# A change to a kernel

A Trainium2 kernel in Tile for eight cores. Each change is traced through the code before it is run; then its result is given, and at the end why.

## The inputs

From the reference program:

~~~python
kernel_name = 'mk_recurrent_d1_jaxref_r8_ba447c'
~~~

The reference program's inputs, by name, type and shape, before any split over the cores:

~~~text
L0_attn_x: bfloat16 [4, 1024, 128]
L0_attn_w_qkv: bfloat16 [128, 384]
L0_attn_b_qkv: bfloat16 [384]
L0_attn_w_out: bfloat16 [128, 128]
L0_attn_b_out: bfloat16 [128]
L0_ffn_gate_w: bfloat16 [16, 128]
L0_ffn_gate_bias: bfloat16 [16]
L0_ffn_Wg: bfloat16 [16, 64, 128]
L0_ffn_Wu: bfloat16 [16, 64, 128]
L0_ffn_Wd: bfloat16 [16, 128, 64]
L0_ffn_Ws_g: bfloat16 [128, 128]
L0_ffn_Ws_u: bfloat16 [128, 128]
L0_ffn_Ws_d: bfloat16 [128, 128]
~~~

## The kernel

This version passes the check below.

~~~python
from concourse import mybir, bass
BF = mybir.dt.bfloat16
F = mybir.dt.float32
I32 = mybir.dt.int32
AF = mybir.ActivationFunctionType
OP = mybir.AluOpType
AX = mybir.AxisListType
E = mybir.EngineType
NEG = -1.0e30
SCALE = 8 ** -0.5
BOUND = 60.0
def input_shard_spec():
    return {"L0_attn_x": (("core_a", "core_b"), None, None)}
def kernel(tc, ins, outs):
    nc = tc.nc
    with (
        tc.sbuf_pool(name="sb", bufs=1) as sb,
        tc.sbuf_pool(name="wk", bufs=3) as wk,
        tc.psum_pool(name="ps", bufs=1) as ps,
    ):
        with tc.manual_schedule():
            build(tc, nc, ins, outs[0], sb, wk, ps)
def build(tc, nc, ins, out, sb, wk, ps):
    V, S, G, T = nc.vector, nc.scalar, nc.gpsimd, nc.tensor
    def U(name, dt=F):
        return ps.tile([128, 2, 512 if dt is F else 1024], dt, name=name, tag="u", bufs=2)
    def P1(name, shape=(128, 512), dt=F):
        return ps.tile(list(shape), dt, name=name, tag="s", bufs=3)
    def mm(o, l, r, st, sp=True):
        return T.matmul(o, lhsT=l, rhs=r, start=st, stop=sp, skip_group_check=True)
    x = ins["L0_attn_x"]
    xs = sb.tile([128, 8, 128], BF, name="xs")
    xv = x[0].rearrange("(s p) d -> p s d", p=128)
    nc.sync.dma_start(out=xs[:, 0:2, :], in_=xv[:, 0:2, :])
    nc.scalar.dma_start(out=xs[:, 2:5, :], in_=xv[:, 2:5, :])
    nc.sync.dma_start(out=xs[:, 5:8, :], in_=xv[:, 5:8, :])
    S.preload_act_table_set("natural_log_exp_and_others")
    wqkv = sb.tile([128, 384], BF, name="wqkv")
    nc.scalar.dma_start(out=wqkv[:], in_=ins["L0_attn_w_qkv"][:, :])
    brow = sb.tile([1, 384], BF, name="brow")
    nc.sync.dma_start(out=brow[:], in_=ins["L0_attn_b_qkv"].rearrange("(o n) -> o n", o=1))
    gw = sb.tile([16, 128], BF, name="gw")
    nc.scalar.dma_start(out=gw[:], in_=ins["L0_ffn_gate_w"][:, :])
    wu = sb.tile([128, 8, 128], BF, name="wu")
    nc.sync.dma_start(out=wu[:], in_=ins["L0_ffn_Wu"].rearrange("e i h -> (e i) h").rearrange("(p r) h -> p r h", r=8))
    wg = sb.tile([128, 8, 128], BF, name="wg")
    nc.sync.dma_start(out=wg[:], in_=ins["L0_ffn_Wg"].rearrange("e i h -> (e i) h").rearrange("(p r) h -> p r h", r=8))
    wsh = sb.tile([128, 3, 128], BF, name="wsh")
    for i, k in enumerate(("L0_ffn_Ws_g", "L0_ffn_Ws_u", "L0_ffn_Ws_d")):
        nc.sync.dma_start(out=wsh[:, i, :], in_=ins[k][:, :])
    wd = sb.tile([128, 16, 64], BF, name="wd")
    nc.sync.dma_start(out=wd[:], in_=ins["L0_ffn_Wd"].rearrange("e h i -> h e i"))
    gb = sb.tile([128, 16], BF, name="gb")
    nc.sync.dma_start(out=gb[:], in_=ins["L0_ffn_gate_bias"].rearrange("(o n) -> o n", o=1).to_broadcast([128, 16]))
    wo = sb.tile([128, 128], BF, name="wo")
    nc.sync.dma_start(out=wo[0:96, :], in_=ins["L0_attn_w_out"][32:128, :])
    nc.sync.dma_start(out=wo[96:128, :], in_=ins["L0_attn_w_out"][0:32, :])
    bo = sb.tile([1, 128], BF, name="bo")
    nc.sync.dma_start(out=bo[:], in_=ins["L0_attn_b_out"].rearrange("(o n) -> o n", o=1))
    par_sp = nc.sync.snap(nc.sync.partition_id() % 2)
    xo = sb.tile([128, 2, 256], BF, name="xo")
    for jp in range(2):
        for jj in range(2):
            nc.sync.dma_start(out=xo[64 * jj : 64 * jj + 64, jp, :].rearrange("t (e d) -> t e d", e=2),
                              in_=x[0, bass.ds(par_sp * 128 + 512 * jp + 256 * jj, 128)].rearrange("(t e) d -> t e d", e=2))
    fill = sb.tile([128, 512], BF, name="fill")
    V.memset(fill[:], 0.0)
    ones = sb.tile([1, 128], BF, name="ones")
    V.memset(ones[:], 1.0)
    eps = sb.tile([128, 1], F, name="eps")
    V.memset(eps[:], 1e-5)
    par_v = nc.vector.snap(nc.vector.partition_id() % 2)
    vG = sb.tile([128, 8, 4, 9], BF, name="vG")
    V.memset(vG[:, :, :, 8:9], 1.0)
    vL = sb.tile([128, 8, 4, 25], BF, name="vL")
    V.memset(vL[:, :, :, 24:25], 1.0)
    gs8 = sb.tile([128, 4, 8], F, name="gs8")
    V.memset(gs8[:], NEG)
    idn = sb.tile([128, 128], BF, name="idn")
    G.memset(idn[:], 0.0)
    G.affine_select(out=idn[:], in_=idn[:], compare_op=OP.not_equal, fill=1.0, base=0, pattern=[[-1, 128]], channel_multiplier=1)
    xnT = sb.tile([128, 9 * 128], BF, name="xnT")
    G.memset(xnT[:, 0:128], 0.0)
    prow = sb.tile([1, 2, 4, 32], BF, name="prow")
    G.memset(prow[:], 0.0)
    c2 = sb.tile([1, 2], BF, name="c2")
    G.memset(c2[:, 0:1], NEG)
    G.memset(c2[:, 1:2], 0.0)
    for t, row in ((1, 27), (0, 9)):
        V.tensor_copy(prow[:, t, :, row : row + 1], c2[:, bass.ds(par_v, 1)].unsqueeze(1).to_broadcast([1, 4, 1]))
    wqk = sb.tile([128, 4, 4, 32], BF, name="wqk")
    G.memset(wqk[:], 0.0)
    bqk = sb.tile([1, 4, 4, 32], BF, name="bqk")
    G.memset(bqk[:], 0.0)
    G.memset(bqk[:, 0, :, 9:10], 1.0)
    G.memset(bqk[:, 1, :, 8:9], 1.0)
    G.memset(bqk[:, 2, :, 27:28], 1.0)
    G.memset(bqk[:, 3, :, 24:27], 1.0)
    wq, wk_, wv_ = wqkv[:, 0:128], wqkv[:, 128:256], wqkv[:, 256:384]
    bq, bk, bv = brow[:, 0:128], brow[:, 128:256], brow[:, 256:384]
    rm4 = sb.tile([128, 3, 4], F, name="rm4")
    G.memset(rm4[:], 1.0)
    G.affine_select(out=rm4[:], in_=rm4[:], compare_op=OP.is_ge, fill=0.0, base=0, pattern=[[-8, 3], [-32, 4]], channel_multiplier=1)
    G.affine_select(out=rm4[:], in_=rm4[:], compare_op=OP.is_ge, fill=0.0, base=7, pattern=[[8, 3], [32, 4]], channel_multiplier=-1)
    G.affine_select(out=rm4[:], in_=rm4[:], compare_op=OP.not_equal, fill=1.0, base=-24, pattern=[[-1, 3], [-32, 4]], channel_multiplier=1)
    G.affine_select(out=rm4[:], in_=rm4[:], compare_op=OP.not_equal, fill=1.0, base=-27, pattern=[[0, 3], [-32, 4]], channel_multiplier=1)
    rmask = sb.tile([128, 3], F, name="rmask")
    for i, src in ((1, wk_), (0, wq)):
        G.tensor_copy(wqk[:, 2 + i, :, 0:24], src[:, 32:128].rearrange("p (a d) -> p a d", a=4))
        G.tensor_copy(wqk[:, i, :, 0:8], src[:, 0:32].rearrange("p (a d) -> p a d", a=4))
    for i, src in ((0, bq), (1, bk)):
        G.tensor_copy(bqk[:, i, :, 0:8], src[:, 0:32].rearrange("p (a d) -> p a d", a=4))
        G.tensor_copy(bqk[:, 2 + i, :, 0:24], src[:, 32:128].rearrange("p (a d) -> p a d", a=4))
    w4 = wqk[:].rearrange("p t a c -> p t (a c)")
    b4 = bqk[:].rearrange("p t a c -> p t (a c)")
    pr = prow[:].rearrange("p t a c -> p t (a c)")
    maskL = sb.tile([128, 32], BF, name="maskL")
    G.memset(maskL[:], 0.0)
    for h in range(2):
        sl = maskL[64 * h : 64 * h + 64, :]
        G.affine_select(out=sl, in_=sl, compare_op=OP.is_ge, fill=NEG, base=0, pattern=[[-1, 32]], channel_multiplier=1)
        G.affine_select(out=sl, in_=sl, compare_op=OP.is_ge, fill=NEG, base=32, pattern=[[1, 32]], channel_multiplier=-1)
    hblk = sb.tile([128, 16], F, name="hblk")
    G.memset(hblk[:], 1.0)
    G.affine_select(out=hblk[:], in_=hblk[:], compare_op=OP.is_ge, fill=0.0, base=0, pattern=[[-8, 16]], channel_multiplier=1)
    G.affine_select(out=hblk[:], in_=hblk[:], compare_op=OP.is_ge, fill=0.0, base=7, pattern=[[8, 16]], channel_multiplier=-1)
    maskD = sb.tile([128, 128], BF, name="maskD")
    G.memset(maskD[:], 0.0)
    G.affine_select(out=maskD[:], in_=maskD[:], compare_op=OP.is_ge, fill=NEG, base=0, pattern=[[1, 128]], channel_multiplier=-1)
    r3 = sb.tile([96, 3], F, name="r3")
    G.memset(r3[:], 1.0)
    G.affine_select(out=r3[:], in_=r3[:], compare_op=OP.is_ge, fill=0.0, base=0, pattern=[[-32, 3]], channel_multiplier=1)
    G.affine_select(out=r3[:], in_=r3[:], compare_op=OP.is_ge, fill=0.0, base=31, pattern=[[32, 3]], channel_multiplier=-1)
    i3 = sb.tile([96, 32], BF, name="i3")
    G.tensor_tensor(i3[:], idn[0:96, 0:32], idn[0:96, 32:64], OP.add)
    G.tensor_tensor(i3[:], i3[:], idn[0:96, 64:96], OP.add)
    pg = ps.tile([128, 512], F, name="pg", tag="w", bufs=1)
    mm(pg[:], fill[:, 0:128], fill[:], True, False)
    def warm(n, cols=368):
        for i in range(n):
            mm(pg[:, 144 : 144 + cols], fill[:, 0:128], fill[:, 0:cols], False)
    warm(75, 70)
    bst = sb.tile([128, 8, 6], F, name="bst")
    mv = sb.tile([128, 8, 2], F, name="mv")
    lnv = sb.tile([128, 8], F, name="lnv")
    rstd = sb.tile([128, 8], F, name="rstd")
    nmr = sb.tile([128, 8], F, name="nmr")
    xn = sb.tile([128, 8, 128], BF, name="xn")
    tp = [P1(f"tp{h}", (128, 544), BF) for h in range(2)]
    wT = sb.tile([128, 3, 9, 128], BF, name="wT")
    wgT, wuT, wdT = wT[:, 0], wT[:, 1], wT[:, 2]
    gwT = sb.tile([128, 16], BF, name="gwT")
    bcol = sb.tile([128, 8], F, name="bcol")
    bab = sb.tile([128, 2], F, name="bab")
    bvc = sb.tile([128, 1], BF, name="bvc")
    def rs(h):
        r = slice(4 * h, 4 * h + 4)
        S.activation(lnv[:, r], mv[:, r, 1], AF.Ln, bias=eps[:, 0:1])
        S.activation(rstd[:, r], lnv[:, r], AF.Exp, scale=-0.5)
    def nrm_s(lo, hi):
        V.scalar_tensor_tensor(nmr[:, lo:hi], mv[:, lo:hi, 0], -1.0, rstd[:, lo:hi], OP.mult, OP.mult)
        for s in range(lo, hi):
            S.activation(xn[:, s, :], xs[:, s, :], AF.Identity, bias=nmr[:, s : s + 1], scale=rstd[:, s : s + 1])
    def nrm_v(s):
        V.tensor_scalar(xn[:, s, :], xs[:, s, :], mv[:, s, 0:1], rstd[:, s : s + 1], OP.subtract, OP.mult)
    for s in range(4):
        V.bn_stats(bst[:, s, :], xs[:, s, :])
    for s in range(4):
        V.bn_aggr(mv[:, s, :], bst[:, s, :])
    rs(0)
    for s in range(4, 8):
        V.bn_stats(bst[:, s, :], xs[:, s, :])
    for s in range(4, 8):
        V.bn_aggr(mv[:, s, :], bst[:, s, :])
    nrm_s(0, 1)
    rs(1)
    for s in range(1, 4):
        nrm_v(s)
    nrm_s(6, 7)
    T.transpose(tp[1][:, 512:528], gw[:], idn[0:16, 0:16])
    for s in range(4):
        T.transpose(tp[0][:, 128 * s : 128 * s + 128], xn[:, s, :], idn[:])
    nrm_v(4)
    nrm_v(5)
    nrm_v(7)
    V.tensor_copy(xnT[:, bass.ds((1 - par_v) * 128, 512)], tp[0][:, 0:512])
    misc = P1("misc")
    for i, row in enumerate([b4[:, t, :] for t in range(4)] + [bq, bk]):
        mm(misc[:, i : i + 1], row, ones[:, 0:1], i == 0)
    mm(misc[0:96, 6:7], bv[:, 32:128], ones[:, 0:1], False)
    mm(misc[96:128, 6:7], bv[:, 0:32], ones[:, 0:1], False)
    warm(1)
    for s in range(4, 8):
        T.transpose(tp[1][:, 128 * (s % 4) : 128 * (s % 4) + 128], xn[:, s, :], idn[:])
    warm(1)
    V.tensor_copy(xnT[:, bass.ds((1 - par_v) * 128 + 512, 512)], tp[1][:, 0:512])
    own = xnT[:, 128 : 128 + 1024].rearrange("p (j two t) -> p j two t", j=4, two=2)[:, :, 0, :]
    V.tensor_copy(bcol[:, 0:7], misc[:, 0:7])
    V.tensor_reduce(rmask[:], rm4[:], AX.X, OP.add)
    V.tensor_copy(gwT[:], tp[1][:, 512:528])
    qT = [sb.tile([128, 512], BF, name=f"qT{t}") for t in range(2)]
    kT = [sb.tile([128, 1024], BF, name=f"kT{t}") for t in range(2)]
    qL = sb.tile([128, 3, 512], BF, name="qL")
    bm = sb.tile([128, 4], F, name="bm")
    bmax = sb.tile([1, 1], F, name="bmax")
    flag = sb.tile([1, 1], I32, name="flag")
    lgv = misc[:, 64:128]
    def kproj(t):
        pk = U("pk")
        for hb in range(2):
            mm(pk[:, hb, :], w4[:, 2 * t + 1, :], xnT[:, 512 * hb : 512 * hb + 512], True, hb == 1)
        mm(pk[:, 0, 0:128], pr[:, t, :], ones[:], False)
        S.activation(kT[t][:], pk[:].rearrange("p b n -> p (b n)"), AF.Identity, bias=bcol[:, 2 * t + 1 : 2 * t + 2])
    def qproj(t):
        pq = P1("pq")
        mm(pq[:], w4[:, 2 * t, :], own, True)
        return pq
    e_ = sb.tile([128, 64], F, name="e_")
    na = sb.tile([128, 64], F, name="na")
    pc = [P1("pc0")]
    mm(pc[0][:], wk_, xnT[:, 0:512], True)
    pq1 = qproj(1)
    pc.append(U("pc1"))
    mm(pc[1][:, 0, :], wk_, xnT[:, 512:1024], True)
    S.activation(qT[1][:], pq1[:], AF.Identity, bias=bcol[:, 2:3])
    xnO = sb.tile([128, 512], BF, name="xnO")
    G.tensor_copy(xnO[:].rearrange("p (j t) -> p j t", j=4), own)
    for r in range(3):
        G.tensor_scalar(qL[:, r, :], qT[1][:], rmask[:, r : r + 1], 0.0, OP.mult, OP.add)
    V.tensor_reduce(bm[:, 0:1], pc[0][:], AX.X, OP.max, apply_absolute_value=True)
    V.tensor_reduce(bm[:, 3:4], pc[1][:, 0, :], AX.X, OP.max, apply_absolute_value=True)
    kproj(1)
    pcq = P1("pcq")
    mm(pcq[:], wq, own, True)
    for j in range(4):
        mm(lgv[:, 16 * j : 16 * j + 16], own[:, j, :], gwT[:], True)
    V.tensor_reduce(bm[:, 1:2], pcq[:], AX.X, OP.max, apply_absolute_value=True)
    V.scalar_tensor_tensor(bab[:], bcol[:, 4:6], -1.0, bcol[:, 4:6], OP.mult, OP.max)
    V.tensor_tensor(bm[:, 0:1], bm[:, 0:1], bm[:, 3:4], OP.max)
    V.tensor_tensor(bm[:, 0:1], bm[:, 0:1], bab[:, 1:2], OP.add)
    V.scalar_tensor_tensor(bm[:, 2:3], bm[:, 1:2], bab[:, 0:1], bm[:, 0:1], OP.add, OP.mult)
    kproj(0)
    mm(misc[0:1, 130:146], bm[:, 2:3], hblk[:], True)
    pq0 = qproj(0)
    V.tensor_copy(bvc[:], bcol[:, 6:7])
    V.tensor_reduce(bmax[:], misc[0:1, 130:146], AX.X, OP.max)
    V.tensor_scalar(flag[:], bmax[:], BOUND / SCALE, None, OP.is_lt)
    S.activation(qT[0][:], pq0[:], AF.Identity, bias=bcol[:, 0:1])
    S.activation(na[:], lgv, AF.Abs)
    S.activation(e_[:], na[:], AF.Exp, scale=-1.0)
    sc = sb.tile([128, 64], F, name="sc")
    rc = sb.tile([128, 64], F, name="rc")
    V.scalar_tensor_tensor(sc[:], lgv, 0.0, e_[:], OP.is_ge, OP.max)
    pw = U("pw")
    for g in (1, 0):
        for i in range(4):
            j, cp = (4 * g + i) // 2, i % 2
            for p2 in range(2):
                st = 128 * (2 * j + 1) + 64 * cp + 32 * p2 - 32
                mm(pw[64 * p2 : 64 * p2 + 64, g, 96 * i : 96 * i + 96], xnT[:, st : st + 64], wv_[:, 32:128], True)
    pv = P1("pv")
    for s in range(8):
        mm(pv[:, 32 * s : 32 * s + 32], xnT[:, 128 * s : 128 * s + 128], wv_[:, 0:32], True)
    for g in (1, 0):
        V.tensor_copy(vL[:, 4 * g : 4 * g + 4, :, 0:24].rearrange("p s a d -> p (s a) d"), pw[:, g, 0:384].rearrange("p (x d) -> p x d", d=24))
    S.copy(vG[:, :, :, 0:8].rearrange("p s h d -> p (s h) d"), pv[:, 0:256].rearrange("p (x d) -> p x d", d=8))
    warm(4)
    safe = nc.values_load(flag[0:1, 0:1], engines=(E.PE, E.DVE, E.Activation, E.Pool), min_val=0, max_val=1)
    with tc.If(safe == 0):
        true_max(tc, nc, sb, U, P1, mm, qT, kT, qL, rmask, maskD, idn)
    sel16 = sb.tile([16, 128], BF, name="sel16")
    G.memset(sel16[:], 1.0)
    G.affine_select(out=sel16[:], in_=sel16[:], compare_op=OP.is_ge, fill=0.0, base=0, pattern=[[1, 128]], channel_multiplier=-8)
    G.affine_select(out=sel16[:], in_=sel16[:], compare_op=OP.is_ge, fill=0.0, base=7, pattern=[[-1, 128]], channel_multiplier=8)
    sf = sb.tile([128, 4, 4, 4], F, name="sf")
    hi = sb.tile([128, 16, 2], F, name="hi")
    s2 = sb.tile([128, 16, 2], F, name="s2")
    s1 = sb.tile([128, 4, 4], F, name="s1")
    m8 = sb.tile([128, 4, 8], F, name="m8")
    off = sb.tile([128, 4, 4], F, name="off")
    mk = sb.tile([128, 4, 16], F, name="mk")
    m9 = sb.tile([128, 4, 8], F, name="m9")
    sel = sb.tile([128, 4, 16], F, name="sel")
    ws = sb.tile([128, 4], F, name="ws")
    cw = sb.tile([128, 4, 16], BF, name="cw")
    cwT = sb.tile([16, 512], BF, name="cwT")
    cwb = sb.tile([128, 512], BF, name="cwb")
    up = sb.tile([128, 9, 512], BF, name="up")
    bo2 = sb.tile([1, 128], BF, name="bo2")
    sc4 = sc[:].rearrange("p (j e) -> p j e", j=4)
    sfx = sf[:].rearrange("p j g e -> p (j g) e")
    def route0():
        V.tensor_scalar(rc[:], e_[:], 1.0, None, OP.add)
        V.reciprocal(rc[:], rc[:])
    def route1():
        V.tensor_tensor(sc[:], sc[:], rc[:], OP.mult)
        V.tensor_tensor(sf[:].rearrange("p j g e -> p j (g e)"), sc4, gb[:].unsqueeze(1).to_broadcast([128, 4, 16]), OP.add)
    def route2():
        V.tensor_tensor(hi[:], sfx[:, :, 0:2], sfx[:, :, 2:4], OP.max)
        V.tensor_tensor(s2[:], sfx[:, :, 0:2], sfx[:, :, 2:4], OP.add)
        V.tensor_tensor(s1[:].rearrange("p j g -> p (j g)"), hi[:, :, 0], hi[:, :, 1], OP.add)
        V.tensor_tensor(s2[:, :, 0], s2[:, :, 0], s2[:, :, 1], OP.max)
    def route3():
        V.tensor_tensor(gs8[:, :, 0:4], s1[:], s2[:, :, 0].rearrange("p (j g) -> p j g", j=4), OP.max)
        for j in range(4):
            V.max(m8[:, j, :], gs8[:, j, :])
    def route4():
        V.tensor_tensor(off[:], gs8[:, :, 0:4], m8[:, :, 1:2].to_broadcast([128, 4, 4]), OP.is_lt)
    def route5():
        V.scalar_tensor_tensor(
            mk[:].rearrange("p j (g e) -> p (j g) e", g=4),
            off[:].rearrange("p j g -> p (j g)").unsqueeze(2).to_broadcast([128, 16, 4]),
            NEG, sfx, OP.mult, OP.add)
    def route6():
        for j in range(4):
            V.max(m9[:, j, :], mk[:, j, :])
    def route7():
        V.tensor_tensor(sel[:], mk[:], m9[:, :, 3:4].to_broadcast([128, 4, 16]), OP.is_ge)
    def route8():
        V.tensor_tensor(sel[:], sel[:], sc4, OP.mult)
    def route9():
        V.tensor_reduce(ws[:], sel[:], AX.X, OP.add)
    def route10():
        V.tensor_scalar(ws[:], ws[:], 1e-20, 0.4, OP.add, OP.mult)
    def route11():
        V.reciprocal(ws[:], ws[:])
    def route12():
        V.tensor_tensor(cw[:], sel[:], ws[:].unsqueeze(2).to_broadcast([128, 4, 16]), OP.mult)
    pcwb = [None, None]
    def cwt():
        pcwb[0] = P1("pcw", (128, 1024), BF)
        for j in range(4):
            T.transpose(pcwb[0][0:16, 128 * j : 128 * j + 128], cw[:, j, :], idn[:])
        V.tensor_copy(cwT[:], pcwb[0][0:16, 0:512])
    def cwbc():
        pcb = P1("pcb")
        mm(pcb[:], sel16[:], cwT[:], True)
        V.tensor_copy(cwb[:], pcb[:])
    def wtr(i, src):
        t = P1("wtr", (128, 1024), BF)
        for r in range(8):
            T.transpose(t[:, 128 * r : 128 * r + 128], src[:, r, :], idn[:])
        V.tensor_copy(wT[:, i, 0:8, :].rearrange("p r h -> p (r h)"), t[:])
    def wtrs():
        t = P1("wtrs", (128, 384), BF)
        for i in range(3):
            T.transpose(t[:, 128 * i : 128 * i + 128], wsh[:, i, :], idn[:])
        V.tensor_copy(wT[:, :, 8, :], t[:].rearrange("p (i h) -> p i h", i=3))
    def upm(r):
        pu = P1("pu")
        mm(pu[:], wuT[:, r, :], xnO[:], True)
        if r < 8:
            V.tensor_tensor(up[:, r, :], pu[:], cwb[:], OP.mult)
        else:
            V.tensor_copy(up[:, r, :], pu[:])
    def outbias():
        pbo = P1("pbo")
        mm(pbo[0:1, 0:128], bvc[:], wo[:], True)
        V.tensor_tensor(bo2[:], pbo[0:1, 0:128], bo[:], OP.add)
    wdv = wd[:].rearrange("h e i -> h (e i)").rearrange("h (p r) -> h r p", r=8)
    ctxT = [sb.tile([128, 256], BF, name=f"ctxT{jp}") for jp in range(2)]
    acc = []
    po = []
    def l_scores(jp, ap):
        u = U("ul")
        for b in range(2):
            mm(u[:, b, 0:384], idn[:], maskL[:].unsqueeze(1).to_broadcast([128, 12, 32]), True, False)
        for jj in range(2):
            for c in range(4):
                for b in range(2):
                    a = 2 * ap + b
                    q0 = 128 * (2 * jp + jj) + 32 * c
                    k0 = 128 * (2 * (2 * jp + jj) + 1) + 32 * (c - 1)
                    col = 192 * jj + 96 * (c // 2)
                    p0 = 64 * (c % 2)
                    mm(u[p0 : p0 + 64, b, col : col + 96], kT[1][32 * a : 32 * a + 32, k0 : k0 + 64],
                       qL[32 * a : 32 * a + 32, :, q0 : q0 + 32], False)
        return u, 384
    def l_out(jp, ap, pt):
        if not acc:
            acc.extend(P1(f"acc{p2}") for p2 in range(2))
        for jj in range(2):
            for b in range(2):
                for c in range(4):
                    a = 2 * ap + b
                    p2, cp = c % 2, c // 2
                    col = 192 * jj + 96 * cp
                    o = 100 * (2 * jj + cp) + 25 * a
                    mm(acc[p2][0:96, o : o + 25], pt[64 * p2 : 64 * p2 + 64, b, col : col + 96],
                       vL[64 * p2 : 64 * p2 + 64, 2 * (2 * jp + jj) + cp, a, :], True)
    cL = [sb.tile([96, 2, 2, 2, 96], BF, name=f"cL{jp}") for jp in range(2)]
    rl = sb.tile([96, 2, 16], F, name="rl")
    rlm = sb.tile([96, 2, 16, 3], F, name="rlm")
    def l_norm(jp):
        av = [acc[p2][0:96, 0:400].rearrange("p (x n) -> p x n", n=25) for p2 in range(2)]
        for p2 in range(2):
            V.reciprocal(rl[:, p2, :], av[p2][:, :, 24])
        V.tensor_tensor(rlm[:].rearrange("p b x r -> p (b x) r"), rl[:].rearrange("p b x -> p (b x)").unsqueeze(2).to_broadcast([96, 32, 3]),
                        r3[:].unsqueeze(1).to_broadcast([96, 32, 3]), OP.mult)
        for p2 in range(2):
            V.tensor_tensor(cL[jp][:, :, :, p2, :].rearrange("p j c (a r d) -> p (j c) a r d", a=4, r=3),
                            acc[p2][0:96, 0:400].rearrange("p (x a n) -> p x a n", a=4, n=25)[:, :, :, 0:24].rearrange("p x a (r d) -> p x a r d", d=8),
                            rlm[:, p2, :, :].rearrange("p (x a) r -> p x a r", a=4).unsqueeze(4).to_broadcast([96, 4, 4, 3, 8]), OP.mult)
    def l_tr(jp):
        ptl = P1("ptl")
        for x in range(8):
            mm(ptl[0:96, 32 * x : 32 * x + 32], cL[jp][:, x // 4, (x // 2) % 2, x % 2, :], i3[:], True)
        V.tensor_copy(ctxT[jp][0:96, :], ptl[0:96, 0:256])
    def g_scores(hp, slots):
        u = U("ug")
        n = 0
        for s in slots:
            w = 512 - 128 * (s // 2)
            for b in range(2):
                a = 2 * hp + b
                mm(u[:, b, n : n + w], kT[0][32 * a : 32 * a + 32, 128 * s : 128 * s + 128], qT[0][32 * a : 32 * a + 32, 512 - w : 512], True, s % 2 == 0)
            n += w
        n = 0
        for s in slots:
            if s % 2:
                for b in range(2):
                    mm(u[:, b, n : n + 128], idn[:], maskD[:], False)
            n += 512 - 128 * (s // 2)
        return u, n
    def g_out(hp, slots, pt):
        n = 0
        for s in slots:
            for b in range(2):
                a = 2 * hp + b
                for j in range(s // 2, 4):
                    c = n + 128 * (j - s // 2)
                    mm(pg[:, 36 * j + 9 * a : 36 * j + 9 * a + 9], pt[:, b, c : c + 128], vG[:, s, a, :], False)
            n += 512 - 128 * (s // 2)
    cG = [sb.tile([128, 2, 32], BF, name=f"cG{jp}") for jp in range(2)]
    rg = sb.tile([128, 2, 8], F, name="rg")
    def g_norm(jp):
        gv = pg[:, 72 * jp : 72 * jp + 72].rearrange("p (h n) -> p h n", n=9)
        V.reciprocal(rg[:, jp, :], gv[:, :, 8])
        V.tensor_tensor(cG[jp][:].rearrange("p j (h d) -> p (j h) d", d=8), gv[:, :, 0:8], rg[:, jp, :].unsqueeze(2).to_broadcast([128, 8, 8]), OP.mult)
    def g_tr(jp):
        ptg = P1("ptg", (128, 1024), BF)
        for jj in range(2):
            T.transpose(ptg[96:128, 128 * jj : 128 * jj + 128], cG[jp][:, jj, :], idn[:], tile_position=(0, 96))
        V.tensor_copy(ctxT[jp][96:128, :], ptg[96:128, 0:256])
    def oproj(jp):
        if not po:
            po.append(P1("po", (128, 2, 2, 128)))
        mm(po[0][:, jp, :, :], ones[:, 0:128], bo2[:].unsqueeze(1).to_broadcast([1, 2, 128]), jp == 0, False)
        for e in range(2):
            mm(po[0][:, jp, e, :], ctxT[jp][:].rearrange("d (t e) -> d e t", e=2)[:, e, :], wo[:], False)
    L = [("l", 1, 0), ("l", 1, 1), ("l", 0, 0), ("l", 0, 1)]
    GU = [("g", hp, sl) for sl in ((0,), (1,), (2,), (3,), (4, 5), (6, 7)) for hp in range(2)]
    units = [L[0], L[1], GU[0], GU[1], L[2], GU[2], GU[3], L[3]] + GU[4:]
    side = {
        0: [route0, wtrs, route1, route2],
        1: [route3, outbias, route4, route5],
        2: [lambda: l_norm(1), route6, lambda: wtr(1, wu)],
        3: [route7, lambda: l_tr(1), route8, route9],
        4: [route10, lambda: upm(8), route11, route12],
        5: [cwt, lambda: wtr(0, wg)],
        6: [cwbc],
        7: [lambda: upm(0)],
        8: [lambda: l_norm(0), lambda: upm(1)],
        9: [lambda: l_tr(0), lambda: upm(2)],
        10: [lambda: upm(3)],
        11: [lambda: upm(4)],
        12: [lambda: g_norm(0), lambda: upm(5)],
        13: [lambda: g_tr(0), lambda: upm(6)],
        14: [lambda: oproj(0), lambda: upm(7)],
        15: [lambda: wtr(2, wdv_)],
    }
    wdv_ = wdv
    every = [sb.tile([128, 8, 256], BF, name=f"every{h}") for h in range(2)]
    mine = [sb.tile([128, 256], BF, name=f"mine{h}") for h in range(2)]
    with tc.collective(replica_groups=[list(range(8))], shared_outs=[e[:] for e in every], sems=2) as cc:
        sco = {}
        def scores(i):
            if i < len(units):
                t = units[i]
                sco[i] = l_scores(*t[1:]) if t[0] == "l" else g_scores(*t[1:])
        def outp(i, pt):
            t = units[i]
            (l_out if t[0] == "l" else g_out)(*t[1:], pt)
        scores(0)
        scores(1)
        for i in range(len(units)):
            u, n = sco[i]
            pt = wk.tile([128, 2, 512], BF, name="pt")
            S.activation(pt[:, :, 0:n], u[:, :, 0:n], AF.Exp, scale=SCALE)
            warm(1)
            scores(i + 2)
            outp(i, pt)
            for f in side.get(i, []):
                f()
        act = sb.tile([128, 2, 9, 256], BF, name="act")
        order = [8, 0, 1, 2, 3, 4, 5, 6, 7]
        steps = [(h, r) for h in (0, 1) for r in order]
        hg = {}
        py = {}
        def hgm(k):
            if k >= len(steps):
                return
            h, r = steps[k]
            if k % 4 == 0:
                hg["t"] = U("hg")
            hg[k] = hg["t"][:, (k % 4) // 2, 256 * (k % 2) : 256 * (k % 2) + 256]
            mm(hg[k], wgT[:, r, :], xnO[:, 256 * h : 256 * h + 256], True)
        def down(k):
            h, r = steps[k]
            if r == 8:
                py[h] = P1(f"py{h}", (128, 2, 128))
                for e in range(2):
                    mm(py[h][:, e, :], xnO[:, 256 * h : 256 * h + 256].rearrange("d (t e) -> d e t", e=2)[:, e, :], idn[:], e == 0, False)
            av = act[:, h, r, :].rearrange("d (t e) -> d e t", e=2)
            for e in range(2):
                mm(py[h][:, e, :], av[:, e, :], wdT[:, r, :], False, r == 7)
        gt = sb.tile([128, 2, 256], BF, name="gt")
        vo = sb.tile([128, 2, 256], F, name="vo")
        def finish(h):
            S.activation(gt[:, h, :], py[h][:].rearrange("p e d -> p (e d)"), AF.Silu)
            V.tensor_tensor(vo[:, h, :], gt[:, h, :], po[0][:, h, :, :].rearrange("p e d -> p (e d)"), OP.mult)
            V.tensor_tensor(mine[h][:], vo[:, h, :], xo[:, h, :], OP.add)
            cc.remote_dma_broadcast_einops(every[h][:], mine[h][:], remote_sem=cc.sems[h], repeat="R p f -> S p R f")
        g_norm(1)
        for k in range(6):
            hgm(k)
        g_tr(1)
        oproj(1)
        for k, (h, r) in enumerate(steps):
            sg = wk.tile([128, 256], BF, name="sg")
            S.activation(sg[:], hg[k], AF.Silu)
            V.tensor_tensor(act[:, h, r, :], sg[:], up[:, r, 256 * h : 256 * h + 256], OP.mult)
            hgm(k + 6)
            down(k)
            if k == 10:
                finish(0)
        finish(1)
        ov = out.rearrange("b (h jj p t e) d -> h jj p t b (e d)", h=2, jj=2, p=2, e=2)
        for h in (0, 1):
            cc.wait_inc(cc.sems[h], 16, acquire=[every[h][:]])
            ev = every[h][:].rearrange("(jj t) (b p) f -> jj p t b f", jj=2, p=2)
            for jj in range(2):
                for p in range(2):
                    (nc.sync if jj == 0 else nc.scalar).dma_start(out=ov[h, jj, p], in_=ev[jj, p])
def true_max(tc, nc, sb, U, P1, mm, qT, kT, qL, rmask, maskD, idn):
    V, G, T = nc.vector, nc.gpsimd, nc.tensor
    band = sb.tile([128, 160], BF, name="band")
    G.memset(band[:], 0.0)
    G.affine_select(out=band[:], in_=band[:], compare_op=OP.is_ge, fill=NEG, base=0, pattern=[[1, 160]], channel_multiplier=-1)
    G.affine_select(out=band[:], in_=band[:], compare_op=OP.is_ge, fill=NEG, base=32, pattern=[[-1, 160]], channel_multiplier=1)
    selm = sb.tile([16, 2, 4, 32], BF, name="selm")
    G.memset(selm[:], 0.0)
    G.affine_select(out=selm[:, 0, :, 8:9], in_=selm[:, 0, :, 8:9], compare_op=OP.not_equal, fill=1.0, base=0, pattern=[[-1, 4], [0, 1]], channel_multiplier=1)
    G.affine_select(out=selm[:, 1, :, 24:27], in_=selm[:, 1, :, 24:27], compare_op=OP.not_equal, fill=1.0, base=-4, pattern=[[-3, 4], [-1, 3]], channel_multiplier=1)
    kL = sb.tile([128, 3, 1024], BF, name="kL")
    for r in range(3):
        V.tensor_scalar(kL[:, r, :], kT[1][:], rmask[:, r : r + 1], None, OP.mult)
    pt = P1("fpt", (128, 1024), BF)
    fu = [U("fu0"), U("fu1")]
    nm = sb.tile([128, 16], F, name="nm")
    nmb = sb.tile([128, 16], BF, name="nmb")
    mT = sb.tile([16, 512], BF, name="mT")
    for j in range(4):
        ns = 2 * j + 2
        for a in range(4):
            u = fu[a % 2]
            uf = u[:].rearrange("p b n -> p (b n)")
            for lo in range(0, ns, 4):
                hi = min(lo + 4, ns)
                mm(uf[:, 128 * lo : 128 * hi], qT[0][32 * a : 32 * a + 32, 128 * j : 128 * j + 128], kT[0][32 * a : 32 * a + 32, 128 * lo : 128 * hi], True, hi != ns)
            mm(uf[:, 128 * ns - 128 : 128 * ns], maskD[:], idn[:], False)
            V.tensor_reduce(nm[:, a : a + 1], uf[:, 0 : 128 * ns], AX.X, OP.max)
        for a in range(4):
            u = fu[a % 2]
            k0 = 128 * (2 * j + 1) - 32
            mm(u[:, 0, 0:480], idn[:], band[:].unsqueeze(1).to_broadcast([128, 3, 160]), True, False)
            mm(u[:, 0, 0:480], qT[1][32 * a : 32 * a + 32, 128 * j : 128 * j + 128], kL[32 * a : 32 * a + 32, :, k0 : k0 + 160], False)
            V.tensor_reduce(nm[:, 4 + 3 * a : 7 + 3 * a], u[:, 0, 0:480].rearrange("p (r n) -> p r n", r=3), AX.X, OP.max)
        V.tensor_scalar(nmb[:], nm[:], -1.0, None, OP.mult)
        T.transpose(pt[0:16, 0:128], nmb[:], idn[:])
        V.tensor_copy(mT[:, 128 * j : 128 * j + 128], pt[0:16, 0:128])
    for t in range(2):
        mm(fu[t][:, 0, :], selm[:, t, :, :].rearrange("p a c -> p (a c)"), mT[:], True)
        V.tensor_tensor(qT[t][:], qT[t][:], fu[t][:, 0, :], OP.add)
    for r in range(3):
        V.tensor_scalar(qL[:, r, :], qT[1][:], rmask[:, r : r + 1], None, OP.mult)
~~~

## The check

Each version is built for the chip and then run in the instruction-level simulator with its race detector on. The run must end, and the outputs must be finite and agree with the reference within bounds. A version can fail by a data race, a semaphore race, a deadlock, NaN or inf, wrong values, a read of memory that it has not written, or a refusal by the build. The simulator fills memory that was never written with NaN and refuses most reads of bytes that still belong to an earlier tile. Tile gives a tile its slot at its first write; tiles of one tag take their slots in the order in which the code first writes them, while other ready work may be reordered; a deadlock over slots is found when the kernel is built. The race detector takes semaphore waits and drains, with what follows from them, as order. Queue order serves between TensorE's matmuls and transposes, except in the row-tile case below; on another engine it does not order a compute instruction's write after an earlier compute instruction's read, whatever the distance. It also counts as data races, when nothing orders them, two engines on one PSUM bank and 32-partition quadrant, reads included; two matmuls from different row tiles of one tiling mode into one bank and quadrant; and two Pool instructions in which different Q7 cores both read or both write the same 16 partitions, the cores being counted from each operand's start partition. A wait on an engine's compute instruction covers its earlier compute instructions. Most reads of SBUF or PSUM bytes last written under another tensor's name are refused, padding included.

## Change 1, to the kernel above

~~~diff
--- before.py
+++ after.py
@@ -41,15 +41,15 @@
     nc.sync.dma_start(out=brow[:], in_=ins["L0_attn_b_qkv"].rearrange("(o n) -> o n", o=1))
     gw = sb.tile([16, 128], BF, name="gw")
     nc.scalar.dma_start(out=gw[:], in_=ins["L0_ffn_gate_w"][:, :])
-    wu = sb.tile([128, 8, 128], BF, name="wu")
-    nc.sync.dma_start(out=wu[:], in_=ins["L0_ffn_Wu"].rearrange("e i h -> (e i) h").rearrange("(p r) h -> p r h", r=8))
-    wg = sb.tile([128, 8, 128], BF, name="wg")
-    nc.sync.dma_start(out=wg[:], in_=ins["L0_ffn_Wg"].rearrange("e i h -> (e i) h").rearrange("(p r) h -> p r h", r=8))
-    wsh = sb.tile([128, 3, 128], BF, name="wsh")
-    for i, k in enumerate(("L0_ffn_Ws_g", "L0_ffn_Ws_u", "L0_ffn_Ws_d")):
-        nc.sync.dma_start(out=wsh[:, i, :], in_=ins[k][:, :])
     wd = sb.tile([128, 16, 64], BF, name="wd")
     nc.sync.dma_start(out=wd[:], in_=ins["L0_ffn_Wd"].rearrange("e h i -> h e i"))
+    wuN = sb.tile([128, 1, 1024], BF, name="wuN")
+    nc.sync.dma_start_transpose(out=wuN[:], in_=ins["L0_ffn_Wu"].rearrange("e i h -> (e i) h"))
+    wsT = [sb.tile([128, 1, 128], BF, name=f"wsT{i}") for i in range(3)]
+    for i, k in ((1, "L0_ffn_Ws_u"), (0, "L0_ffn_Ws_g"), (2, "L0_ffn_Ws_d")):
+        nc.sync.dma_start_transpose(out=wsT[i][:], in_=ins[k][:, :])
+    wgN = sb.tile([128, 1, 1024], BF, name="wgN")
+    nc.sync.dma_start_transpose(out=wgN[:], in_=ins["L0_ffn_Wg"].rearrange("e i h -> (e i) h"))
     gb = sb.tile([128, 16], BF, name="gb")
     nc.sync.dma_start(out=gb[:], in_=ins["L0_ffn_gate_bias"].rearrange("(o n) -> o n", o=1).to_broadcast([128, 16]))
     wo = sb.tile([128, 128], BF, name="wo")
@@ -67,6 +67,9 @@
     V.memset(fill[:], 0.0)
     ones = sb.tile([1, 128], BF, name="ones")
     V.memset(ones[:], 1.0)
+    qG = sb.tile([128, 4, 512], BF, name="qG")
+    for a in range(4):
+        V.memset(qG[:, a, :], 0.0)
     eps = sb.tile([128, 1], F, name="eps")
     V.memset(eps[:], 1e-5)
     par_v = nc.vector.snap(nc.vector.partition_id() % 2)
@@ -115,11 +118,11 @@
     b4 = bqk[:].rearrange("p t a c -> p t (a c)")
     pr = prow[:].rearrange("p t a c -> p t (a c)")
     maskL = sb.tile([128, 32], BF, name="maskL")
-    G.memset(maskL[:], 0.0)
+    G.memset(maskL[:], 3.0e38)
     for h in range(2):
         sl = maskL[64 * h : 64 * h + 64, :]
-        G.affine_select(out=sl, in_=sl, compare_op=OP.is_ge, fill=NEG, base=0, pattern=[[-1, 32]], channel_multiplier=1)
-        G.affine_select(out=sl, in_=sl, compare_op=OP.is_ge, fill=NEG, base=32, pattern=[[1, 32]], channel_multiplier=-1)
+        G.affine_select(out=sl, in_=sl, compare_op=OP.is_ge, fill=0.0, base=0, pattern=[[-1, 32]], channel_multiplier=1)
+        G.affine_select(out=sl, in_=sl, compare_op=OP.is_ge, fill=0.0, base=32, pattern=[[1, 32]], channel_multiplier=-1)
     hblk = sb.tile([128, 16], F, name="hblk")
     G.memset(hblk[:], 1.0)
     G.affine_select(out=hblk[:], in_=hblk[:], compare_op=OP.is_ge, fill=0.0, base=0, pattern=[[-8, 16]], channel_multiplier=1)
@@ -147,8 +150,16 @@
     nmr = sb.tile([128, 8], F, name="nmr")
     xn = sb.tile([128, 8, 128], BF, name="xn")
     tp = [P1(f"tp{h}", (128, 544), BF) for h in range(2)]
-    wT = sb.tile([128, 3, 9, 128], BF, name="wT")
-    wgT, wuT, wdT = wT[:, 0], wT[:, 1], wT[:, 2]
+    wdT = sb.tile([128, 8, 128], BF, name="wdT")
+    wdv = wd[:].rearrange("h e i -> h (e i)").rearrange("h (p r) -> h r p", r=8)
+    wgv = wgN[:, 0, :].rearrange("d (p r) -> d r p", r=8)
+    wuv = wuN[:, 0, :].rearrange("d (p r) -> d r p", r=8)
+    def wgT(r):
+        return wgv[:, r, :] if r < 8 else wsT[0][:, 0, :]
+    def wuT(r):
+        return wuv[:, r, :] if r < 8 else wsT[1][:, 0, :]
+    def wdTr(r):
+        return wdT[:, r, :] if r < 8 else wsT[2][:, 0, :]
     gwT = sb.tile([128, 16], BF, name="gwT")
     bcol = sb.tile([128, 8], F, name="bcol")
     bab = sb.tile([128, 2], F, name="bab")
@@ -189,7 +200,10 @@
         mm(misc[:, i : i + 1], row, ones[:, 0:1], i == 0)
     mm(misc[0:96, 6:7], bv[:, 32:128], ones[:, 0:1], False)
     mm(misc[96:128, 6:7], bv[:, 0:32], ones[:, 0:1], False)
-    warm(1)
+    wtp = ps.tile([128, 2, 1024], BF, name="wtp", tag="u", bufs=2)
+    for r in range(8):
+        T.transpose(wtp[:, 0, 128 * r : 128 * r + 128], wdv[:, r, :], idn[:])
+    S.copy(wdT[:].rearrange("p r h -> p (r h)"), wtp[:, 0, :])
     for s in range(4, 8):
         T.transpose(tp[1][:, 128 * (s % 4) : 128 * (s % 4) + 128], xn[:, s, :], idn[:])
     warm(1)
@@ -246,6 +260,8 @@
     V.tensor_reduce(bmax[:], misc[0:1, 130:146], AX.X, OP.max)
     V.tensor_scalar(flag[:], bmax[:], BOUND / SCALE, None, OP.is_lt)
     S.activation(qT[0][:], pq0[:], AF.Identity, bias=bcol[:, 0:1])
+    for a in range(4):
+        G.tensor_copy(qG[32 * a : 32 * a + 32, a, :], qT[0][32 * a : 32 * a + 32, :])
     S.activation(na[:], lgv, AF.Abs)
     S.activation(e_[:], na[:], AF.Exp, scale=-1.0)
     sc = sb.tile([128, 64], F, name="sc")
@@ -267,7 +283,7 @@
     warm(4)
     safe = nc.values_load(flag[0:1, 0:1], engines=(E.PE, E.DVE, E.Activation, E.Pool), min_val=0, max_val=1)
     with tc.If(safe == 0):
-        true_max(tc, nc, sb, U, P1, mm, qT, kT, qL, rmask, maskD, idn)
+        true_max(tc, nc, sb, U, P1, mm, qT, kT, qL, qG, rmask, maskD, idn)
     sel16 = sb.tile([16, 128], BF, name="sel16")
     G.memset(sel16[:], 1.0)
     G.affine_select(out=sel16[:], in_=sel16[:], compare_op=OP.is_ge, fill=0.0, base=0, pattern=[[1, 128]], channel_multiplier=-8)
@@ -336,19 +352,9 @@
         pcb = P1("pcb")
         mm(pcb[:], sel16[:], cwT[:], True)
         V.tensor_copy(cwb[:], pcb[:])
-    def wtr(i, src):
-        t = P1("wtr", (128, 1024), BF)
-        for r in range(8):
-            T.transpose(t[:, 128 * r : 128 * r + 128], src[:, r, :], idn[:])
-        V.tensor_copy(wT[:, i, 0:8, :].rearrange("p r h -> p (r h)"), t[:])
-    def wtrs():
-        t = P1("wtrs", (128, 384), BF)
-        for i in range(3):
-            T.transpose(t[:, 128 * i : 128 * i + 128], wsh[:, i, :], idn[:])
-        V.tensor_copy(wT[:, :, 8, :], t[:].rearrange("p (i h) -> p i h", i=3))
     def upm(r):
         pu = P1("pu")
-        mm(pu[:], wuT[:, r, :], xnO[:], True)
+        mm(pu[:], wuT(r), xnO[:], True)
         if r < 8:
             V.tensor_tensor(up[:, r, :], pu[:], cwb[:], OP.mult)
         else:
@@ -357,14 +363,11 @@
         pbo = P1("pbo")
         mm(pbo[0:1, 0:128], bvc[:], wo[:], True)
         V.tensor_tensor(bo2[:], pbo[0:1, 0:128], bo[:], OP.add)
-    wdv = wd[:].rearrange("h e i -> h (e i)").rearrange("h (p r) -> h r p", r=8)
     ctxT = [sb.tile([128, 256], BF, name=f"ctxT{jp}") for jp in range(2)]
     acc = []
     po = []
     def l_scores(jp, ap):
         u = U("ul")
-        for b in range(2):
-            mm(u[:, b, 0:384], idn[:], maskL[:].unsqueeze(1).to_broadcast([128, 12, 32]), True, False)
         for jj in range(2):
             for c in range(4):
                 for b in range(2):
@@ -374,8 +377,12 @@
                     col = 192 * jj + 96 * (c // 2)
                     p0 = 64 * (c % 2)
                     mm(u[p0 : p0 + 64, b, col : col + 96], kT[1][32 * a : 32 * a + 32, k0 : k0 + 64],
-                       qL[32 * a : 32 * a + 32, :, q0 : q0 + 32], False)
+                       qL[32 * a : 32 * a + 32, :, q0 : q0 + 32], True)
         return u, 384
+    def l_mask(jp, ap, pt):
+        for b in range(2):
+            v = pt[:, b, 0:384].rearrange("p (x q) -> p x q", q=32)
+            G.tensor_tensor(v, v, maskL[:].unsqueeze(1).to_broadcast([128, 12, 32]), OP.min)
     def l_out(jp, ap, pt):
         if not acc:
             acc.extend(P1(f"acc{p2}") for p2 in range(2))
@@ -412,16 +419,16 @@
         for s in slots:
             w = 512 - 128 * (s // 2)
             for b in range(2):
-                a = 2 * hp + b
-                mm(u[:, b, n : n + w], kT[0][32 * a : 32 * a + 32, 128 * s : 128 * s + 128], qT[0][32 * a : 32 * a + 32, 512 - w : 512], True, s % 2 == 0)
+                mm(u[:, b, n : n + w], kT[0][:, 128 * s : 128 * s + 128], qG[:, 2 * hp + b, 512 - w : 512], True)
             n += w
+        return u, n
+    def g_mask(hp, slots, pt):
         n = 0
         for s in slots:
             if s % 2:
-                for b in range(2):
-                    mm(u[:, b, n : n + 128], idn[:], maskD[:], False)
+                v = pt[:, :, n : n + 128]
+                G.affine_select(out=v, in_=v, compare_op=OP.is_ge, fill=0.0, base=0, pattern=[[0, 2], [1, 128]], channel_multiplier=-1)
             n += 512 - 128 * (s // 2)
-        return u, n
     def g_out(hp, slots, pt):
         n = 0
         for s in slots:
@@ -452,24 +459,23 @@
     GU = [("g", hp, sl) for sl in ((0,), (1,), (2,), (3,), (4, 5), (6, 7)) for hp in range(2)]
     units = [L[0], L[1], GU[0], GU[1], L[2], GU[2], GU[3], L[3]] + GU[4:]
     side = {
-        0: [route0, wtrs, route1, route2],
+        0: [route0, route1, route2],
         1: [route3, outbias, route4, route5],
-        2: [lambda: l_norm(1), route6, lambda: wtr(1, wu)],
-        3: [route7, lambda: l_tr(1), route8, route9],
-        4: [route10, lambda: upm(8), route11, route12],
-        5: [cwt, lambda: wtr(0, wg)],
+        2: [route6],
+        3: [lambda: l_norm(1), route7, route8, route9],
+        4: [route10, lambda: l_tr(1), lambda: upm(8), route11, route12],
+        5: [cwt],
         6: [cwbc],
         7: [lambda: upm(0)],
-        8: [lambda: l_norm(0), lambda: upm(1)],
-        9: [lambda: l_tr(0), lambda: upm(2)],
-        10: [lambda: upm(3)],
+        8: [lambda: upm(1)],
+        9: [lambda: l_norm(0), lambda: upm(2)],
+        10: [lambda: l_tr(0), lambda: upm(3)],
         11: [lambda: upm(4)],
-        12: [lambda: g_norm(0), lambda: upm(5)],
-        13: [lambda: g_tr(0), lambda: upm(6)],
-        14: [lambda: oproj(0), lambda: upm(7)],
-        15: [lambda: wtr(2, wdv_)],
+        12: [lambda: upm(5)],
+        13: [lambda: g_norm(0), lambda: upm(6)],
+        14: [lambda: g_tr(0), lambda: upm(7)],
+        15: [lambda: oproj(0)],
     }
-    wdv_ = wdv
     every = [sb.tile([128, 8, 256], BF, name=f"every{h}") for h in range(2)]
     mine = [sb.tile([128, 256], BF, name=f"mine{h}") for h in range(2)]
     with tc.collective(replica_groups=[list(range(8))], shared_outs=[e[:] for e in every], sems=2) as cc:
@@ -478,20 +484,28 @@
             if i < len(units):
                 t = units[i]
                 sco[i] = l_scores(*t[1:]) if t[0] == "l" else g_scores(*t[1:])
-        def outp(i, pt):
+        pts = {}
+        def outp(i):
             t = units[i]
-            (l_out if t[0] == "l" else g_out)(*t[1:], pt)
+            (l_out if t[0] == "l" else g_out)(*t[1:], pts[i])
         scores(0)
         scores(1)
+        due = {}
+        for i in range(len(units)):
+            due.setdefault(i + (2 if units[i][0] == "l" else 1), []).append(i)
         for i in range(len(units)):
             u, n = sco[i]
-            pt = wk.tile([128, 2, 512], BF, name="pt")
+            t = units[i]
+            pt = pts[i] = wk.tile([128, 2, 512], BF, name="pt", bufs=4)
             S.activation(pt[:, :, 0:n], u[:, :, 0:n], AF.Exp, scale=SCALE)
-            warm(1)
+            (l_mask if t[0] == "l" else g_mask)(*t[1:], pt)
             scores(i + 2)
-            outp(i, pt)
+            for k in due.get(i, []):
+                outp(k)
             for f in side.get(i, []):
                 f()
+        for k in due.get(len(units), []):
+            outp(k)
         act = sb.tile([128, 2, 9, 256], BF, name="act")
         order = [8, 0, 1, 2, 3, 4, 5, 6, 7]
         steps = [(h, r) for h in (0, 1) for r in order]
@@ -504,7 +518,7 @@
             if k % 4 == 0:
                 hg["t"] = U("hg")
             hg[k] = hg["t"][:, (k % 4) // 2, 256 * (k % 2) : 256 * (k % 2) + 256]
-            mm(hg[k], wgT[:, r, :], xnO[:, 256 * h : 256 * h + 256], True)
+            mm(hg[k], wgT(r), xnO[:, 256 * h : 256 * h + 256], True)
         def down(k):
             h, r = steps[k]
             if r == 8:
@@ -513,7 +527,7 @@
                     mm(py[h][:, e, :], xnO[:, 256 * h : 256 * h + 256].rearrange("d (t e) -> d e t", e=2)[:, e, :], idn[:], e == 0, False)
             av = act[:, h, r, :].rearrange("d (t e) -> d e t", e=2)
             for e in range(2):
-                mm(py[h][:, e, :], av[:, e, :], wdT[:, r, :], False, r == 7)
+                mm(py[h][:, e, :], av[:, e, :], wdTr(r), False, r == 7)
         gt = sb.tile([128, 2, 256], BF, name="gt")
         vo = sb.tile([128, 2, 256], F, name="vo")
         def finish(h):
@@ -542,7 +556,7 @@
             for jj in range(2):
                 for p in range(2):
                     (nc.sync if jj == 0 else nc.scalar).dma_start(out=ov[h, jj, p], in_=ev[jj, p])
-def true_max(tc, nc, sb, U, P1, mm, qT, kT, qL, rmask, maskD, idn):
+def true_max(tc, nc, sb, U, P1, mm, qT, kT, qL, qG, rmask, maskD, idn):
     V, G, T = nc.vector, nc.gpsimd, nc.tensor
     band = sb.tile([128, 160], BF, name="band")
     G.memset(band[:], 0.0)
@@ -584,3 +598,5 @@
         V.tensor_tensor(qT[t][:], qT[t][:], fu[t][:, 0, :], OP.add)
     for r in range(3):
         V.tensor_scalar(qL[:, r, :], qT[1][:], rmask[:, r : r + 1], None, OP.mult)
+    for a in range(4):
+        V.tensor_copy(qG[32 * a : 32 * a + 32, a, :], qT[0][32 * a : 32 * a + 32, :])
~~~

### Trace

1. Hunks in order.
 - Loads: `wu`, `wg`, `wsh` give way to `wuN`, `wgN` [128,1,1024] and three `wsT` [128,1,128], filled by `dma_start_transpose` on sync; `wd` loads earlier.
 - `qG` [128,4,512] is new and zeroed on Vector.
 - `maskL` becomes a multiplexing bound: 3.0e38 inside the band, 0 outside.
 - `wT` is replaced by `wdT` and the accessors `wgT(r)`, `wuT(r)`, `wdTr(r)`.
 - `wtp`, tag "u", takes eight transposes and an `S.copy`, in place of one `warm(1)`.
 - Pool copies four 32-row blocks of `qT[0]` to `qG`; `true_max` refreshes them.
 - `wtr`, `wtrs` and the mask matmuls go; `l_mask` and `g_mask` act on `pt` on Pool.
 - `side` is shifted; `pt` gets `bufs=4`; output matmuls are delayed through `due`.

2. Are the transposed weights laid out as before? The old code loaded row p*8+r at `[p, r, h]` and transposed each r, giving [h, p]. `wuN` holds [h, row]; `"d (p r) -> d r p"` with r=8 selects column p*8+r. For r=0 that is columns 0, 8, ..., 1016; for r=7 it is 7, ..., 1023. Both agree. The shared index 8 maps to `wsT[0]` gate, `wsT[1]` up, `wsT[2]` down, as the old `wsh` order did. A stationary operand with step 8 is only an element step along the partition.

3. Are the DMA transposes legal? The Trainium skill's DMA page asks for HWDGE, an SBUF destination, a 2-byte dtype and a partition count that is a multiple of 16. Sync, BF tiles, and 1024 or 128 source rows meet these. All five are issued from one queue, so there is one transposing stream. The same page warns of remote writes beside transposes; Tile serializes transposes against remote sends, and this core's `finish(0)` depends on `py`, hence on `wsT` and `wgN`. The three-dimensional output form of the builder call is not visible in the printed lines and stays a small unknown.

4. `wtp`: 2×1024 BF is 4096 bytes, the size of every "u" tile; banks are 4+3+1=8. It is the first "u" tile, `pc1` the second, and `pk` of `kproj(1)` takes the first slot after `S.copy`. Only `wtp[:, 0, :]` is read, and eight 128-column transposes fill it. Each transpose has unit step and even length, so the two-at-a-time write rule does no harm. PE waits for the `wd` DMA, which waits on nothing. `wdT[:, r, :]` equals the old third transpose.

5. `qG`: Vector zeros all four planes; Pool then writes rows 32a..32a+31 of plane a. Could different Q7 cores collide? For every a the cores count from 32a, but rows and planes are distinct between the four, so these four do not collide with one another. The zeroing is on another engine, tracked as a write after write. Operands start at 32a on both sides. In `true_max` the refresh follows the add into `qT[0]`, so both paths leave current data.

6. `g_scores` now contracts all 128 rows. For head a, rows of other heads meet zeros in `qG`; `kT[0]` there is finite, its largest magnitude being the 1e30 of `prow`, so products are zero. First trip, slots (0,): w=512, n=0..512. Middle, (4,5): w=256 each, n=512. Last, (6,7): w=128, n=256. Every column is written once with start, so a later start in the bank clears bits without affecting values.

7. `l_scores` without the mask matmul: does every element read get written? jj gives 0 or 192, c//2 adds 0 or 96, c%2 picks partitions 0-63 or 64-127; together 128×384 in each bank. Row tiles: bank b holds only head 2*ap+b, so one row tile per bank. Reuse of the slot waits for the exp that read it.

8. Masks. `l_mask` takes min(exp, 3.0e38) in the band and min(exp, 0) outside; 3.0e38 is finite in bf16. The affine conditions are unchanged. Padding keys still carry NEG through row 27. Unmasked exponentials stay under e^60 when `safe`; on the other path an overflow outside the band becomes 0 through min. `g_mask` keeps q-p>=0, exactly `maskD`'s rule, at the same n for odd s; pattern [[0,2],[1,128]] matches [128,2,128].

9. Does Pool's read of `maskL` meet a cross-core hazard? Rows 64-127 were written by `affine_select` with cores counted from 64, and are now read by cores 4-7. The qL `G.tensor_scalar` comes later on Pool; PE waits for it, the exp waits for PE, `l_mask` waits for the exp. That chain covers the earlier Pool writes.

10. `due`: 2:[0], 3:[1,2], 4:[3], 6:[4,5], 7:[6], 9:[7,8], 10:[9], ..., 16:[15], the last run after the loop. `pt` i reuses the slot of i-4, whose output came at i-2 at the latest, earlier in PE's order. No cycle arises from four slots.

11. Consumers. `l_norm(1)` at 3 follows units 0 and 1; unit 4 overwrites `acc` at 6. `l_norm(0)` at 9 follows unit 7. `g_norm(0)` at 13 needs slots 0..3, the last being unit 11, whose output ran at 12. `oproj(0)` at 15 follows `g_tr(0)` at 14 and `l_tr(0)` at 10. `g_norm(1)` follows unit 15.

12. Tag "s": `pbo` is first written at trip 1 and released, then `acc0`, `acc1` at trip 2 hold two slots until trip 9. The third rotates through `ptl`, `pu`, `pcw`, `pcb`, `pu`, each freed by a Vector copy. `l_tr(1)` at 4 reads `cL` and `i3`, not `acc`. At the end `po`, `py0` and `py1` use exactly three, with `ptg` of `g_tr(1)` freed before `py0`. Nothing waits on a tile issued behind it.

13. Names and space: no printed use of `wT`, `wsh`, `wu`, `wg` or `wtr` remains; `maskD` is still used in `true_max`. Growth is 13056-11776=1280 bytes a partition, which is small.

14. No fault follows from any step. The riskiest new access is Pool rewriting `pt` in place between exp and `outp`, ordered by tracked dependencies on `pt`; for `maskL` the chain of step 9 closes it. The remaining doubt is the builder's view of `dma_start_transpose` with the [128,1,n] output. The forecast is a pass.

Verdict before the run: it passes the check (chance of passing: 81 in 100).

### Result

The version was refused by the build.

~~~text
AssertionError: tensor_tensor on nc.gpsimd: min with in0 dt.bfloat16, in1 dt.bfloat16 and out dt.bfloat16 has no Pool-engine datapath: with a floating-point out the Pool engine runs only pow, or add, subtract and mult on floating-point inputs (neuron-cc: NCC_IBIR766 "the Pool engine only supports pow/add/subtract/mult for float TensorTensor", or NCC_IXCG966 / NCC_IXCG083 when in0 is a 32- or 64-bit integer); use nc.vector.tensor_tensor
~~~

## Trying a fix

The message says that the Pool engine has no datapath for `min` on bfloat16 inputs with a bfloat16 output; a floating-point `tensor_tensor` there runs only pow, add, subtract and mult. `l_mask` issues exactly that: `G.tensor_tensor(v, v, maskL..., OP.min)`, where `pt` and `maskL` are both BF. Change 1 added that line. The other Pool `tensor_tensor` calls, the two that build `i3`, use add, and `g_mask` uses `affine_select`. A repair must keep the min itself. A Pool mult by 0 or 1 would turn an exponential that overflowed outside the band on the `safe == 0` path into inf times 0, hence NaN. The same min on Vector keeps the bound 3.0e38 or 0, the shapes and the place between exp and output matmuls.

~~~diff
--- before.py
+++ after.py
@@ -383,5 +383,5 @@
         for b in range(2):
             v = pt[:, b, 0:384].rearrange("p (x q) -> p x q", q=32)
-            G.tensor_tensor(v, v, maskL[:].unsqueeze(1).to_broadcast([128, 12, 32]), OP.min)
+            V.tensor_tensor(v, v, maskL[:].unsqueeze(1).to_broadcast([128, 12, 32]), OP.min)
     def l_out(jp, ap, pt):
         if not acc:
~~~

The refused form occurs nowhere else, and both Vector inputs are SBUF tensors starting at partition 0. Tile makes the min wait for the exp and for Pool's writes of `maskL`, and the output matmuls wait for the min. Exp i needs scores issued two trips earlier and, from i = 4 on, a `pt` slot freed behind mins and outputs of earlier trips, so Vector closes no cycle. No space is added. A second fault could still show in the simulation, which has not run: the DMA transposes or Pool's copies into `qG`. A pass is likely. Chance of passing: 82 in 100.

The patched version passed the check.

The run confirms that the min builds on Vector and that the whole version agrees with the reference; the patched version was not run on a chip. The patch cures the fault for the check and gives up only the local mask's place on Pool. "A repair must keep the min itself" is too strong: selects with fill 0.0, as in `g_mask`, could keep the mask on Pool, though no run tested them.

## Why change 1 failed

The rule is the builder's: an elementwise operation of two tensors on Pool is legal only for the pairs of operation and dtype that the engine's datapath offers, and this is tested when the instruction is created, before any question of order. The rule comes from the build's message. Before the change no such instruction was at risk: the band mask was added in PSUM by a matmul with `idn`.

On a chip. The build refuses this version, so no program exists and nothing reaches a chip.

The trace in hindsight. Step 8 went wrong. It checked what "`l_mask` takes min(exp, 3.0e38) in the band and min(exp, 0) outside" computes, but not whether Pool can run `OP.min` on bf16. Step 14 called Pool's in-place rewrite of `pt` the riskiest access, yet weighed only its ordering. The doubt it left open, the form of the DMA transposes, was cleared by the passing run.

The diff line showed engine and operation together, and the tile declarations gave the dtypes. The printed kernel gave a cue, not proof: every earlier Pool `tensor_tensor` is an add, and every other min or max `tensor_tensor` is on `V`. To settle it called for knowing Pool's list of operations.

Step 1 also misdescribes `maskL` as a "multiplexing bound"; it is an upper clamp. Step 12's "each freed by a Vector copy" is loose: for r below 8 `upm` frees `pu` with a Vector multiply, which leaves the slot argument as it was. Step 14's "No fault follows from any step" is false because of the refused min.

To carry over. When a change puts a tensor_tensor on the Pool engine, check the ALU operation against the dtypes before its ordering: with a floating-point output the builder accepts only pow, or add, subtract and mult on floating-point inputs, so a bf16 min is refused.
